# A change to a kernel

A Trainium2 kernel in Tile. Each change is traced through the code before it is run; then its result is given, and at the end why.

## The inputs

From the reference program:

~~~python
kernel_name = 'mk_gnn_preln_d1_gnn_r8_bad59f'
def setup_inputs(seed: int=0):
    np.random.seed(seed)
    _w = jnp.asarray
    def _rec_inputs():
        import jax
        import jax.numpy as jnp
        _gk = jax.random.key(seed)
        x = -0.0003713 + 1 * jax.random.normal(jax.random.fold_in(_gk, 1), (12500, 256), jnp.float32)
        src = jax.random.randint(jax.random.fold_in(_gk, 2), (200000,), 0, 12500, jnp.int32)
        dst = jnp.minimum((12500 * jax.random.uniform(jax.random.fold_in(_gk, 3), (200000,)) ** 2.0).astype(jnp.int32), 99999)
        _o = jnp.argsort(dst, stable=True)
        src = src[_o]
        dst = dst[_o]
        return (x, src, dst)
    x, src, dst = _rec_inputs()
    def _L0_gnn_setup():
        import jax, jax.numpy as jnp
        import numpy as np
        N, HID, HEADS = (6250, 256, 8)
        D = HID // HEADS
        E = 100000
        def _gnn_layer(x, edge_index, Wq, bq, Wk, bk, Wv, bv, Wskip, bskip, gamma, beta):
            n = x.shape[0]
            src, dst = (edge_index[0], edge_index[1])
            q = (x @ Wq + bq).reshape(n, HEADS, D)
            k = (x @ Wk + bk).reshape(n, HEADS, D)
            v = (x @ Wv + bv).reshape(n, HEADS, D)
            logits = jnp.einsum('ehd,ehd->eh', q[dst], k[src]) / jnp.sqrt(jnp.float32(D))
            seg_max = jax.ops.segment_max(logits, dst, num_segments=n)
            expv = jnp.exp(logits - seg_max[dst])
            denom = jax.ops.segment_sum(expv, dst, num_segments=n)
            attn = expv / denom[dst]
            agg = jax.ops.segment_sum(attn[:, :, None] * v[src], dst, num_segments=n)
            out = agg.reshape(n, HID) + (x @ Wskip + bskip)
            h = jax.nn.gelu(out, approximate=False)
            y = x + h
            mu = jnp.mean(y, axis=-1, keepdims=True)
            var = jnp.var(y, axis=-1, keepdims=True)
            return (y - mu) / jnp.sqrt(var + 1e-05) * gamma + beta
        key = jax.random.key(seed)
        ks = jax.random.split(key, 12)
        s = 0.02
        x = jax.random.normal(ks[0], (N, HID), dtype=jnp.float32)
        edge_index = jax.random.randint(ks[1], (2, E), 0, N, dtype=jnp.int64)
        Wq = jax.random.normal(ks[2], (HID, HID), dtype=jnp.float32) * s
        bq = jnp.zeros((HID,), dtype=jnp.float32)
        Wk = jax.random.normal(ks[3], (HID, HID), dtype=jnp.float32) * s
        bk = jnp.zeros((HID,), dtype=jnp.float32)
        Wv = jax.random.normal(ks[4], (HID, HID), dtype=jnp.float32) * s
        bv = jnp.zeros((HID,), dtype=jnp.float32)
        Wskip = jax.random.normal(ks[5], (HID, HID), dtype=jnp.float32) * s
        bskip = jnp.zeros((HID,), dtype=jnp.float32)
        gamma = jnp.ones((HID,), dtype=jnp.float32)
        beta = jnp.zeros((HID,), dtype=jnp.float32)
        return {'x': x, 'edge_index': edge_index, 'Wq': Wq, 'bq': bq, 'Wk': Wk, 'bk': bk, 'Wv': Wv, 'bv': bv, 'Wskip': Wskip, 'bskip': bskip, 'gamma': gamma, 'beta': beta}
    _L0_gnn_all = _L0_gnn_setup()
    _L0_gnn_in = {k: v for k, v in _L0_gnn_all.items() if k in ('Wq', 'bq', 'Wk', 'bk', 'Wv', 'bv', 'Wskip', 'bskip', 'gamma', 'beta')}
    del _L0_gnn_all
    return {'x': x, 'src': src, 'dst': dst, 'L0_gnn_Wq': _L0_gnn_in['Wq'], 'L0_gnn_bq': _L0_gnn_in['bq'], 'L0_gnn_Wk': _L0_gnn_in['Wk'], 'L0_gnn_bk': _L0_gnn_in['bk'], 'L0_gnn_Wv': _L0_gnn_in['Wv'], 'L0_gnn_bv': _L0_gnn_in['bv'], 'L0_gnn_Wskip': _L0_gnn_in['Wskip'], 'L0_gnn_bskip': _L0_gnn_in['bskip'], 'L0_gnn_gamma': _L0_gnn_in['gamma'], 'L0_gnn_beta': _L0_gnn_in['beta']}
~~~

## The kernel

This version passes the check below. Parts that the changes do not touch are left out, as marked.

~~~python
import math
from contextlib import ExitStack
import concourse.bass as bass
import concourse.tile as tile
from concourse import mybir
from concourse._compat import with_exitstack
from concourse.bass import ds
from concourse.masks import make_identity
F32 = mybir.dt.float32
BF16 = mybir.dt.bfloat16
I32 = mybir.dt.int32
AF = mybir.ActivationFunctionType
# ... lines 13 to 17 left out
P = 128
HEADS = 8
# ... lines 20 to 22 left out
S = 8
K = 3
CH = K * P
# ... lines 26 to 39 left out
def gnn_kernel(ctx: ExitStack, tc: tile.TileContext, x, src, dst, Wq, bq, Wk, bk, Wv, bv,
               Wskip, bskip, gamma, beta, out):
    nc = tc.nc
    N, HID = x.shape
    E = src.shape[0]
    D = HID // HEADS
    KC = HID // P
    SUMS = HEADS * (D + 1)
    KV = 2 * HID
    NBLK = N // P + 1
    NP = NBLK * P
    NB = next(n for n in (7, 6, 5, 4, 3, 2, 1) if NBLK % n == 0)
# ... lines 52 to 70 left out
    def weights(t, w):
        return nc.sync.dma_start(t, w.rearrange("(c p) n -> p c n", p=P))
# ... lines 73 to 75 left out
    def pieces(b3, b, scale, places=range(2)):
        with tc.tile_pool(name="pcs", bufs=1) as pool:
# ... lines 78 to 98 left out
    def transposed(pool, psum, h):
        ps = psum.tile([P, KC, P], F32, name="ps_t")
        for c in range(KC):
            nc.tensor.transpose(ps[:, c, :], h[:, c * P:(c + 1) * P], ident)
        hT = pool.tile([P, KC, P], F32, name="hT")
# ... lines 104 to 114 left out
    def project(between):
# ... lines 116 to 123 left out
        with tc.tile_pool(name="proj_c", bufs=1) as cpool, \
                tc.tile_pool(name="proj", bufs=2) as pool, \
                tc.tile_pool(name="proj_ps", bufs=2, space=PSUM) as psum:
            def load(b0, n):
                xt = pool.tile([P, 6, HID], F32, name="x_in", bufs=3)[:, :n, :]
# ... lines 129 to 146 left out
            def prepare(g):
# ... lines 148 to 151 left out
                xt = x_in[g]
# ... lines 153 to 174 left out
            for g, (b0, n) in enumerate(zip(starts, sizes)):
# ... lines 176 to 197 left out
                for b in range(n):
                    hT, turned = transposed(pool, psum, h[:, b, :])
# ... lines 200 to 211 left out
    def queries(q_tab):
        with tc.tile_pool(name="qry", bufs=2) as pool, \
                tc.tile_pool(name="qry_ps", bufs=2, space=PSUM) as psum:
            for b in range(NBLK):
                h = pool.tile([P, HID], F32, name="h_q")
                nc.sync.dma_start(h, h_tab[b * P:(b + 1) * P, :])
                hT, _ = transposed(pool, psum, h)
# ... lines 219 to 226 left out
    def finish(pool, psum, n, xt, sums, weights, h, b_s, bet, o):
# ... lines 228 to 233 left out
        for b in range(n):
            hT, _ = transposed(pool, psum, h[:, b, :])
# ... lines 236 to 253 left out
    NST = -(-(LEN + LEN // 128) // (CH - 1))
# ... lines 255 to 271 left out
    with tc.tile_pool(name="pln", bufs=1) as pool, tc.tile_pool(name="pln_e", bufs=1) as ep, \
            tc.tile_pool(name="pln_ps", bufs=1, space=PSUM) as psum:
        at = []
# ... lines 275 to 286 left out
    with branch.Else():
# ... lines 288 to 291 left out
        with tc.tile_pool(name="gfin", bufs=2) as pool, \
                tc.tile_pool(name="gfin_c", bufs=1) as cpool, \
                tc.tile_pool(name="gfin_ps", bufs=2, space=PSUM) as psum:
# ... lines 295 to 298 left out
            for b0 in range(0, NBLK, NB):
                xt = pool.tile([P, NB, HID], F32, name="x_f")
                sums = pool.tile([P, NB, SUMS], F32, name="sums")
# ... lines 302 to 311 left out
                for t, tab, w in ((sums, gtab, SUMS), (h, h_tab, HID)):
                    nc.sync.dma_start(t, tab[b0 * P:(b0 + NB) * P, :w]
                                      .rearrange("(b p) d -> p b d", p=P))
                s4 = sums.rearrange("p b (h d) -> p b h d", h=HEADS)
                finish(pool, psum, NB, xt, s4[:, :, :, :D], s4[:, :, :, D], h, b_s, bet, o)
# ... lines 317 to 344 left out
def early_rows(tc, pool, psum, src, n, NST, ident, late):
# ... lines 346 to 348 left out
    nc.sync.dma_start(rows_i, bass.AP(tensor=src.tensor,
                                      offset=src.offset + EARLY * STEP + (K - 1) * P - 1,
# ... lines 351 to 353 left out
    ps = psum.tile([P, K, NST], F32, name="ps_i")
    late(nc.tensor.transpose(ps[:, 0, :n], rows_f, ident[:n, :n]))
    at = pool.tile([P, n], I32, name="rows_at")
    nc.vector.tensor_copy(at, ps[:, 0, :n])
    return at
def gather_early(nc, pool, x, at, x_early):
    n, _, HID = x_early.shape
# ... lines 361 to 371 left out
def make_plan(tc, pool, ep, psum, src, dst, N, LEN, NST, SLACK, NT, dram, ident, flag, idx, d0_row,
              slot_row, e_tab, pen_tab, products, early):
# ... lines 374 to 397 left out
    gathers = early()
# ... lines 399 to 421 left out
    step = pool.tile([NST, 1], F32, name="step")
    nc.gpsimd.iota(step, pattern=[[0, 1]], base=0, channel_multiplier=STEP,
                   allow_small_or_imprecise_dtypes=True)
    at = pool.tile([NST, S], F32, name="at_f")
# ... lines 426 to 441 left out
    for s in range(S):
        ps = psum.tile([P, K, NST], F32, name="ps_i")
        for j in range(K):
# ... lines 445 to 458 left out
    turn = pool.tile([NST, S], F32, name="turn")
    nc.vector.tensor_tensor(turn, df[:, :, CH - 1], last, op=OP.min)
    nc.vector.tensor_sub(turn, turn, d0)
# ... lines 462 to 466 left out
    line = pool.tile([1, 2, S], F32, name="line")
# ... lines 468 to 498 left out
    nc.vector.tensor_scalar(full, done, float(P), None, op0=OP.is_ge)
# ... lines 500 to 550 left out
    ps = psum.tile([1, 3, P], F32, name="ps_w")
# ... lines 552 to 566 left out
    slot = pool.tile([NST, CH], F32, name="slot_n")
    nc.gpsimd.iota(slot, pattern=[[1, CH]], base=0, channel_multiplier=0,
                   allow_small_or_imprecise_dtypes=True)
# ... lines 570 to 586 left out
    pen = pool.tile([NST, S, CH + 1], F32, name="pen", tag="sch")
    nc.vector.memset(pen[:, :, 0:1], -BIG)
    nc.vector.memset(pen[:, :, CH:], -BIG)
    nc.vector.tensor_tensor(pen[:, :, 1:CH], dl[:, :, 1:], dl[:, :, :CH - 1], op=OP.is_equal)
    nc.vector.tensor_scalar(pen[:, :, 1:CH], pen[:, :, 1:CH], BIG, -BIG, op0=OP.mult,
                            op1=OP.add)
    for i in range(2):
        nc.gpsimd.dma_start(pen_tab[:, i], pen)
# ... lines 595 to 602 left out
    row(5, lambda t: nc.vector.tensor_tensor(t, dl, turn[:, :, None].to_broadcast([NST, S, CH]),
# ... lines 604 to 613 left out
    ps = psum.tile([2, P], F32, name="ps_w")
# ... lines 615 to 628 left out
def make_near(tc, near, near_n, late):
    nc = tc.nc
    wide = S * WN
    with tc.tile_pool(name="near", bufs=1) as pool:
# ... lines 633 to 687 left out
def walk_streams(tc, N, HID, NST, KL, many, ident, idx, d0_row, slot_row, near, near_n, e_tab, pen_tab, h_tab,
# ... lines 689 to 691 left out
    KV = kv_tab.shape[1]
    SUMS = HID + HEADS
    D = HID // HEADS
    SH = S * HEADS
    KC = HID // P
# ... lines 697 to 700 left out
    def keep(ins):
        before = latest.get(ins.ins.engine)
        if before is not None:
            tc.add_manual_dep(ins.ins, before, mybir.DependencyInfo(
                mybir.DependencyClass.NoSync, mybir.DependencyReason.DATA), reason="kept order")
        latest[ins.ins.engine] = ins.ins.name
        return ins
    def loaded(a, most):
        return nc.values_load_multi_w_load_instructions(
            a, engines=[SP], min_val=0, max_val=most,
            skip_runtime_bounds_check_because=IN_RANGE)[1]
    class Pair:
        own, depth = "", 2
        def __init__(self, pool, m, ps_h, ps_o, keep):
            self.pool, self.m, self.ps_h, self.ps_o, self.keep = pool, m, ps_h, ps_o, keep
        def places(self):
# ... lines 717 to 726 stand in the diff
            rows = loaded(slot_row[0:1, self.m, 2:4], S * NT - P)
            for b, (node, row) in enumerate(zip(nodes, rows)):
                self.keep(nc.sync.dma_start(self.sums[:, b, :], tab[ds(row, P), :]))
                self.keep(nc.sync.dma_start(self.x[:, b, :], x[ds(node, P), :]))
                self.keep(nc.sync.dma_start(self.h[:, b, :], h_tab[ds(node, P), :]))
        def divisors(self):
            self.den = self.pool.tile([P, 2, HEADS], F32, name="den")
            self.keep(nc.vector.tensor_scalar(self.den, self.sums[:, :, :HEADS], 1e-30, None,
                                              op0=OP.max))
            self.keep(nc.vector.reciprocal(self.den, self.den))
        def turn(self):
            ps = self.ps_h()
            for b in range(2):
# ... lines 740 to 748 stand in the diff
                self.den[:, :, :, None].to_broadcast([P, 2, HEADS, D])))
        def skip(self):
            self.ps = self.ps_o()
            self.keep(nc.tensor.matmul(self.ps, one_row, b_s3, start=True, stop=False,
                                       skip_group_check=True))
            for b in range(2):
                for c in range(KC):
                    self.keep(nc.tensor.matmul(self.ps[:, b, :], self.hT[:, b, c, :], w_s[:, c, :],
                                               start=False, stop=False, skip_group_check=True))
# ... lines 758 to 763 left out
        def stats(self):
            self.keep(nc.vector.tensor_add(self.g, self.g, self.h))
            st = self.pool.tile([P, 2, 6], F32, name="st")
            self.mv = self.pool.tile([P, 2, 2], F32, name="mv" + self.own, bufs=self.depth)
            for b in range(2):
                self.keep(nc.vector.bn_stats(st[:, b, :], self.g[:, b, :]))
            for b in range(2):
                self.keep(nc.vector.bn_aggr(self.mv[:, b, :], st[:, b, :]))
        def root(self):
            self.rstd = self.pool.tile([P, 2], F32, name="rstd" + self.own, bufs=self.depth)
            self.keep(nc.scalar.activation(self.rstd, self.mv[:, :, 1], AF.Sqrt, bias=eps))
# ... lines 775 to 795 left out
        def store(self, b):
            if b == 0 and not self.own:
                self.nodes = loaded(slot_row[0:1, self.m, 0:2], N - P)
            self.keep(nc.sync.dma_start(out[ds(self.nodes[b], P), :], self.y[:, b, :]))
    class Last(Pair):
        own, depth = "_l", 4
        def __init__(self, pool, m, room, ps_h, ps_o, keep):
            Pair.__init__(self, pool, m, ps_h, ps_o, keep)
            self.room = room
        def places(self):
            room = self.room
            self.sums = room[:, :2 * SUMS].rearrange("p (b d) -> p b d", b=2)
# ... lines 808 to 815 stand in the diff
            for b, node in enumerate(self.nodes):
                self.keep(nc.sync.dma_start(self.x[:, b, :], x[ds(node, P), :]))
                self.keep(nc.sync.dma_start(self.h[:, b, :], h_tab[ds(node, P), :]))
        def find_sums(self):
            self.rows = loaded(slot_row[0:1, self.m, 2:4], S * NT - P)
        def fetch_sums(self):
            for b, row in enumerate(self.rows):
                self.keep(nc.sync.dma_start(self.sums[:, b, :], tab[ds(row, P), :]))
    rest = []
    with ExitStack() as es:
# ... lines 826 to 832 stand in the diff
        work = pool_of("work", 2)
        fin = pool_of("fin", 2)
        qe_ps = pool_of("qe_ps", 2, space=PSUM)
        hot_ps = pool_of("hot_ps", 2, space=PSUM)
        xt_ps = pool_of("xt_ps", 1, space=PSUM)
        ag_ps = pool_of("ag_ps", 1, space=PSUM)
        ones = one.tile([P, 1], F32, name="ones")
        nc.vector.memset(ones, 1.0)
        low0 = one.tile([SH, 1], F32, name="low0")
# ... lines 842 to 851 left out
        def table_of(function):
            keep(nc.scalar.activation(dummy[:, 1:2], dummy[:, 0:1], function))
        def tiles_of(c):
            return KL if c == NST - 1 else K
        step = [dict() for _ in range(NST + 3)]
        def where(s):
            return (0, NARROW[s], WNN) if s in NARROW else (s // 2 - 1, s % 2 * WN, WN)
        def prefetch(c):
            g = step[c]
            g["et"] = early.tile([6 * S, CH], BF16, name="et")
# ... lines 862 to 873 stand in the diff
        def turn_windows(c, part):
            g = step[c]
            tiles = (range(1), range(1, 3))[part]
            ps = hot_ps.tile([P, 2, KC, P], F32, name="ps_hot")[:, :len(tiles)]
            for b, i in enumerate(tiles):
                for k in range(KC):
                    keep(nc.tensor.transpose(ps[:, b, k, :], g["hw"][:, i, k * P:(k + 1) * P],
                                             ident))
            g["hwT"] = hold.tile([P, 2, KC, P], F32, name="hwT", bufs=1)[:, :len(tiles)]
            keep(nc.scalar.copy(g["hwT"], ps))
        def queries(c, part):
            g = step[c]
            if part == 0:
                g["qw"] = hold.tile([P, 3, HID], F32, name="qw")
# ... lines 888 to 892 left out
            for b in range(n):
                for k in range(KC):
                    keep(nc.tensor.matmul(ps[:, b, :], g["hwT"][:, b, k, :], w_q[:, k, :],
                                          start=False, stop=k == KC - 1, skip_group_check=True))
            keep(nc.scalar.copy(g["qw"][:, tiles, :], ps))
        def gather(c, j):
            t = gath.tile([P, S, KV], F32, name="kv")
            for s in range(1 if is_early(c) and j == K - 1 else 0, S):
# ... lines 901 to 903 left out
            step[c].setdefault("kv", []).append(t)
        def gather_next(c, j):
            if c + 2 < NST and j < tiles_of(c + 2):
                gather(c + 2, j)
        def is_early(c):
            return EARLY <= c < NST - 1
        def early_fetch(c):
            if is_early(c):
                step[c]["xe"] = hold.tile([P, HID], F32, name="xe")
                keep(nc.sync.dma_start(step[c]["xe"], x_early[c - EARLY]))
        def early_stats(c):
            g = step[c]
            st = hold.tile([P, 6], F32, name="st_e")
            g["mv"] = hold.tile([P, 2], F32, name="mv_e")
            g["rs"] = hold.tile([P, 2], F32, name="rs_e")
            keep(nc.vector.bn_stats(st, g["xe"]))
            keep(nc.vector.bn_aggr(g["mv"], st))
        def early_root(c):
            g = step[c]
            keep(nc.scalar.activation(g["rs"][:, 0:1], g["mv"][:, 1:2], AF.Sqrt, bias=eps))
        def early_normal(c):
            g = step[c]
            keep(nc.vector.reciprocal(g["rs"][:, 0:1], g["rs"][:, 0:1]))
            keep(nc.vector.scalar_tensor_tensor(g["rs"][:, 1:2], g["mv"][:, 0:1], -1.0,
                                                g["rs"][:, 0:1], op0=OP.mult, op1=OP.mult))
            keep(nc.scalar.activation(g["xe"], g["xe"], AF.Relu, scale=g["rs"][:, 0:1],
                                      bias=g["rs"][:, 1:2]))
        def early_turn(c):
            g = step[c]
            ps = hot_ps.tile([P, 2, KC, P], F32, name="ps_hot")[:, 0]
            for k in range(KC):
                keep(nc.tensor.transpose(ps[:, k, :], g["xe"][:, k * P:(k + 1) * P], ident))
            g["xT"] = hold.tile([P, KC, P], F32, name="xT_e", bufs=1)
            keep(nc.scalar.copy(g["xT"], ps))
        def early_project(c):
            g = step[c]
            ps = hot_ps.tile([P, 2 * HID], F32, name="ps_hot")
            keep(nc.tensor.matmul(ps, one_row, b_kv3.rearrange("o b d -> o (b d)"), start=True,
                                  stop=False, skip_group_check=True))
            for k in range(KC):
                keep(nc.tensor.matmul(ps, g["xT"][:, k, :], w_kv[:, k, :], start=False,
                                      stop=k == KC - 1, skip_group_check=True))
            keep(nc.scalar.copy(g["kv"][K - 1][:, 0, :], ps))
# ... lines 947 to 954 left out
        def hot_n(c, j):
            n = near_n.shape[1]
            if j == 0:
                step[c]["to_n"] = hot.tile([P, K, n], F32, name="to_n", bufs=1)
            ps = hot_ps.tile([P, S * WN], F32, name="ps_hot")[:, :n]
            keep(nc.tensor.matmul(ps, step[c]["et"][:, j * P:(j + 1) * P], near_n, start=True,
                                  stop=True))
            keep(nc.scalar.activation(step[c]["to_n"][:, j, :], ps, AF.Relu, scale=-1.0,
                                      bias=ones))
        def spread(c, j, half):
            g = step[c]
            ps = qe_ps.tile([P, 2, 2, HID], F32, name="ps_qe")
            for a in range(2):
                for b in range(2):
                    r = slice(b * WN, (b + 1) * WN)
                    keep(nc.tensor.matmul(ps[:, b, a, :],
                                          g["to_e"][r, 2 * half + a, j * P:(j + 1) * P],
                                          g["qw"][r, (half + a) * half, :], start=True, stop=True))
            g["qe", half] = ps
        def times(c, j, half):
            g = step[c]
            k = g["kv"][j][:, 4 * half:4 * half + 4, :HID].rearrange("p (a b) d -> p a b d", a=2)
            keep(nc.vector.tensor_tensor(k, g["qe", half].rearrange("p b a d -> p a b d"), k,
                                         op=OP.mult))
        def total(c, j):
            g = step[c]
            if j == 0:
                g["L"] = work.tile([P, K, SH], F32, name="L")
            keep(nc.vector.tensor_reduce(g["L"][:, j, :].rearrange("p (s h) -> p s h", s=S),
                                         g["kv"][j][:, :, :HID].rearrange(
                                             "p s (h d) -> p s h d", h=HEADS),
                                         AX.X, OP.add))
        def turn(c, j):
            g = step[c]
            if j == 0:
                g["xt"] = xt_ps.tile([P, 512], F32, name="ps_x")
            keep(nc.tensor.transpose(g["xt"][:SH, j * P:(j + 1) * P], g["L"][:, j, :], ident))
            if j == 0:
                keep(nc.scalar.copy(g["xt"][:SH, 0:1],
                                    low0 if c == 0 else step[c - 1]["M"][:, CH - 1:]))
        def maxima(c):
            g = step[c]
            n = tiles_of(c) * P
            X, R, pen = g["xt"][:SH, :n], g["xt"][SH:, :n], g["pen"]
            M = g["M"] = work.tile([SH, CH], F32, name="M")[:, :n]
            W = g["W"] = work.tile([SH, CH], F32, name="W", bufs=1)[:, :n]
            keep(nc.vector.tensor_tensor_scan(R, pen[:SH, :n], X, -BIG, op0=OP.add, op1=OP.max))
            keep(nc.vector.tensor_tensor_scan(mirrored(M, 0, n), mirrored(pen[SH:, :], 1, n),
                                              mirrored(R, 0, n), -BIG, op0=OP.add, op1=OP.max))
            keep(nc.vector.tensor_tensor(W, X, M, op=OP.subtract))
# ... lines 1005 to 1018 stand in the diff
                                    g["w"][:, j, :].rearrange("p (s h) -> p s h", s=S)))
        def weigh(c, j):
            g = step[c]
            t = g["vw"][j]
            wj = g["w"][:, j, :].rearrange("p (s h) -> p s h", s=S)
            keep(nc.vector.tensor_tensor(
                t[:, :, HEADS:].rearrange("p s (h d) -> p s h d", h=HEADS),
                wj[:, :, :, None].to_broadcast([P, S, HEADS, D]),
                g["kv"][j][:, :, HID:].rearrange("p s (h d) -> p s h d", h=HEADS), op=OP.mult))
            if j == 0:
                keep(nc.vector.tensor_tensor(t[:, :, :HEADS], wj, wden[c % 2], op=OP.mult))
        def add_up(c, i, tiles=range(K)):
            g = step[c]
            streams = [s for s in range(S) if where(s)[0] == i]
            if tiles[0] == 0:
                g["ps", i] = (hot_ps.tile([P, 2 * HID], F32, name="ps_hot")
                              if i == 1 or i == 2 and c > NST - 3 else
                              ag_ps.tile([P, 2 * HID], F32, name="ps_a"))[:, :SUMS]
            ps = g["ps", i]
            for j in tiles:
                for s in streams:
                    _, at, w = where(s)
                    keep(nc.tensor.matmul(ps[at:at + w, :],
                                          g["to_n"][:, j, i * P + at:i * P + at + w],
                                          g["vw"][j][:, s, :], start=j == 0,
                                          stop=j == tiles_of(c) - 1, skip_group_check=True))
            if tiles[-1] < tiles_of(c) - 1:
                return
            if i == 0:
                g["sums"] = work.tile([P, 3, SUMS], F32, name="sums_w", bufs=1)
                g["nodes"] = nodes(c)
            keep(nc.scalar.copy(g["sums"][:, i, :], ps))
            if c + 1 < NST:
                for s in streams:
                    at = where(s)[1]
                    keep(nc.scalar.copy(step[c + 1]["kv"][0][0:1, s, HID - HEADS:],
                                        ps[at:at + 1, :]))
            for s in streams:
                _, at, w = where(s)
                keep(nc.sync.dma_start(table[s, ds(g["nodes"][s], USED[w]), :],
                                       g["sums"][at + 1:at + 1 + USED[w], i, :]))
        due = {}
        for m in range(NPAIR):
            due.setdefault(min(NST, FIN_FIRST + m * FIN_RATE // 32), []).append(m)
        assert all(len(ms) == 1 for c, ms in due.items() if c < NST)
        rest = due.get(NST - 1, []) + due.get(NST, [])
        extra = [m for m in rest if m >= SURE]
        rest = [m for m in rest if m < SURE]
        prefetch(0)
# ... lines 1068 to 1089 stand in the diff
            hot_e(1, i)
        for j in range(K - 1):
            for half in range(2):
                times(0, j, half)
                spread(0, j + 1, half)
            total(0, j)
            if j == 0:
                nc.vector.memset(step[0]["kv"][0][0:1, :, HID - HEADS:], 0.0)
            turn(0, j)
        assert len(rest) <= 4
        lasts, banks = [], {}
        def room(i):
            if i % 2 == 0:
                room.tile = gath.tile([P, S, KV], F32, name="kv").rearrange("p s d -> p (s d)")
            half = S * KV // 2
            return room.tile[:, i % 2 * half:i % 2 * half + half]
# ... lines 1106 to 1111 left out
        def last(i):
            if i < len(rest):
                lasts.append(Last(fin, rest[i], room(i),
                                  lambda: hot_ps.tile([P, 2, KC, P], F32, name="ps_hot"),
                                  bank(i), keep))
                lasts[i].fetch_rows()
        pair = before = None
        for c in range(NST - 1):
            pair_next = None
            if c in due:
                pair_next = Pair(fin, due[c][0],
                                 lambda: hot_ps.tile([P, 2, KC, P], F32, name="ps_hot"),
# ... lines 1124 to 1146 stand in the diff
                pair.turn()
                pair.divisors()
# ... lines 1149 to 1168 stand in the diff
                before.store(1)
            if c == NST - 2:
                for i in range(4):
                    last(i)
            if pair:
                pair.add()
            if c + 2 < NST:
# ... lines 1176 to 1227 stand in the diff
        c = NST - 1
        for j in range(tiles_of(c)):
            if tiles_of(c) == K and j < 2:
                times(c, K - 1, j)
            hot_n(c, j)
            if tiles_of(c) == K and j == 1:
                total(c, K - 1)
        if tiles_of(c) == K:
            turn(c, K - 1)
        maxima(c)
        if pair:
            table_of(AF.Gelu)
            pair.divisors()
            pair.divide()
        if before:
            before.factors()
        turn_back(c)
        weights(c)
        weigh(c, 0)
        if pair:
            pair.add()
            pair.gelu()
        if before:
            before.normal()
            before.shifted()
        for p in lasts[:1]:
            p.turn()
        for j in range(1, tiles_of(c) - 1):
            weigh(c, j)
        for i in range(3):
            add_up(c, i, range(tiles_of(c) - 1))
        weigh(c, tiles_of(c) - 1)
        for p in lasts:
            p.find_sums()
        for i in range(3):
            add_up(c, i, range(tiles_of(c) - 1, tiles_of(c)))
        for p in lasts[:1]:
            p.skip()
        if before:
            before.scale()
        for p in lasts:
            p.fetch_sums()
        if pair:
            pair.stats()
            pair.root()
            pair.factors()
            pair.normal()
            pair.shifted()
            pair.scale()
            table_of(AF.Gelu)
        for p in lasts[1:]:
            p.turn()
            p.skip()
        for p in (before, pair):
            if p:
                p.store(0)
                p.store(1)
# ... lines 1285 to 1289 left out
        table_of(AF.Sqrt)
        for i in range(len(lasts) + 2):
            if i < len(lasts):
                lasts[i].stats()
                lasts[i].root()
# ... lines 1295 to 1298 left out
            if i > 1:
                lasts[i - 2].scale()
                lasts[i - 2].store(0)
                lasts[i - 2].store(1)
        if extra:
            with tc.If(many > 0):
                for m in extra:
                    p = Pair(fin, m, lambda: hot_ps.tile([P, 2, KC, P], F32, name="ps_hot"),
                             lambda: ag_ps.tile([P, 2 * HID], F32, name="ps_a").rearrange(
                                 "p (b d) -> p b d", b=2), lambda ins: ins)
                    for stage in (p.fetch, p.turn, p.skip, p.divisors, p.divide, p.add, p.gelu,
                                  p.stats, p.root, p.factors, p.normal, p.shifted, p.scale):
                        stage()
                    for b in range(2):
                        p.store(b)
def walk_partitions(tc, src, dst, N, NP, HID, ident, flag, q_tab, kv_tab, table, dram):
    nc = tc.nc
    E = src.shape[0]
    KV = kv_tab.shape[1]
    D = HID // HEADS
    SUMS = HID + HEADS
    ROW = SUMS + HEADS
    T = 8
# ... lines 1322 to 1325 left out
    SC = HEADS * (T + 1)
    sorted_d = dram.tile([P * C, 2], I32, name="sorted_d")
    walk = ExitStack()
    edge = walk.enter_context(tc.tile_pool(name="edge", bufs=1))
    dst_i = load_edges(nc, edge, dst, E, C, N, "dst_g")
    src_i = load_edges(nc, edge, src, E, C, 0, "src_g")
    with tc.tile_pool(name="zero", bufs=1) as pool:
# ... lines 1333 to 1339 left out
        nc.vector.memset(first0[:, :SUMS], 0.0)
        nc.vector.memset(first0[:, SUMS:], -BIG)
# ... lines 1342 to 1345 left out
    same = edge.tile([P, C], F32, name="same")
    slot = edge.tile([P, C], I32, name="slot")
    label = edge.tile([P, 2], F32, name="label")
    with tc.tile_pool(name="prep", bufs=1) as pool:
# ... lines 1350 to 1364 left out
    PEN = []
    for i in range(2):
        pen = edge.tile([P, SC + 1], F32, name=f"pen{i}")
        nc.vector.memset(pen, -BIG)
        PEN.append(pen)
    gath = walk.enter_context(tc.tile_pool(name="gath", bufs=3))
    acc = walk.enter_context(tc.tile_pool(name="acc", bufs=4))
    small = walk.enter_context(tc.tile_pool(name="small", bufs=3))
    loaded = {}
    def gather(c):
        qt = gath.tile([P, T, HID], F32, name="qt")
        kvt = gath.tile([P, T, KV], F32, name="kvt")
# ... lines 1377 to 1387 left out
    for c in range(NCHUNK):
# ... lines 1389 to 1391 left out
        X = small.tile([P, HEADS, T + 1], F32, name="X")
        if c:
            nc.scalar.copy(X[:, :, 0], prev_m[:, :, T])
# ... lines 1395 to 1399 left out
        pen = PEN[c % 2]
        nc.scalar.activation(
            pen[:, :SC].rearrange("p (h t) -> p h t", h=HEADS)[:, :, 1:],
            same[:, None, c * T:(c + 1) * T].to_broadcast([P, HEADS, T]), AF.Copy,
            scale=BIG, bias=-BIG)
        R = small.tile([P, HEADS, T + 1], F32, name="R")
        M = small.tile([P, HEADS, T + 1], F32, name="M")
        nc.vector.tensor_tensor_scan(R.rearrange("p h t -> p (h t)"), pen[:, :SC],
                                     X.rearrange("p h t -> p (h t)"), -BIG,
                                     op0=OP.add, op1=OP.max)
        nc.vector.tensor_tensor_scan(mirrored(M, 0, SC), mirrored(pen, 1, SC), mirrored(R, 0, SC),
                                     -BIG, op0=OP.add, op1=OP.max)
        W = small.tile([P, HEADS, T + 1], F32, name="W")
        nc.vector.tensor_sub(W, X, M)
        nc.scalar.activation(W, W, AF.Exp)
        A = acc.tile([P, T + 1, ROW], F32, name="A")
        if c:
            nc.vector.tensor_mul(heads(A[:, 0, :SUMS]), heads(prev_a[:, T, :SUMS]),
                                 W[:, :, 0:1].to_broadcast([P, HEADS, D + 1]))
        else:
            nc.vector.memset(A[:, 0, :SUMS], 0.0)
        a4 = A[:, 1:, :SUMS].rearrange("p t (h d) -> p t h d", h=HEADS)
        w3 = W[:, :, 1:].rearrange("p h t -> p t h")
# ... lines 1423 to 1425 left out
        nc.scalar.copy(a4[:, :, :, D], w3)
        nc.scalar.copy(A[:, 1:, SUMS:], M[:, :, 1:].rearrange("p h t -> p t h"))
        for j in range(T):
            t = c * T + j
            nc.vector.scalar_tensor_tensor(A[:, j + 1, :SUMS], A[:, j, :SUMS], same[:, t:t + 1],
                                           A[:, j + 1, :SUMS], op0=OP.mult, op1=OP.add)
# ... lines 1432 to 1440 left out
    with tc.tile_pool(name="mrg", bufs=1) as pool, \
            tc.tile_pool(name="mrg_ps", bufs=1, space=PSUM) as psum:
# ... lines 1443 to 1451 left out
        ps = psum.tile([P, 2, P], F32, name="ps_lab")
# ... lines 1453 to 1458 left out
        pen = pool.tile([P, 2, 2, P], F32, name="mpen")
        nc.vector.tensor_scalar(pen, eq, BIG, -BIG, op0=OP.mult, op1=OP.add)
        best = pool.tile([P, 2, 2, HEADS], F32, name="best")
        wide = pool.tile([P, HEADS, P], F32, name="wide")
        for j in range(2):
            mT = psum.tile([P, HEADS, P], F32, name="ps_m")
            for h in range(HEADS):
                nc.tensor.transpose(mT[:, h, :],
                                    part[j][:, SUMS + h:SUMS + h + 1].to_broadcast([P, P]), ident)
            for i in range(2):
                nc.vector.tensor_tensor(wide, mT, pen[:, i, j, None, :].to_broadcast([P, HEADS, P]),
# ... lines 1470 to 1472 left out
        scaled = pool.tile([P, 2, SUMS], F32, name="scaled")
        for i in range(2):
            nc.vector.tensor_max(fac[:, i], best[:, i, 0], best[:, i, 1])
            nc.vector.tensor_sub(fac[:, i], part[i][:, SUMS:], fac[:, i])
        nc.scalar.activation(fac, fac, AF.Exp)
        for i in range(2):
            nc.vector.tensor_mul(heads(scaled[:, i]), heads(part[i][:, :SUMS]),
                                 fac[:, i, :, None].to_broadcast([P, HEADS, D + 1]))
        tri = pool.tile([P, 2, P], F32, name="tri")
        step = pool.tile([P, P], F32, name="step")
        nc.gpsimd.iota(step, pattern=[[-1, P]], base=0, channel_multiplier=1,
                       allow_small_or_imprecise_dtypes=True)
# ... lines 1485 to 1487 left out
        before = pool.tile([P, 2, P], F32, name="before")
        for i in range(2):
            nc.vector.tensor_mul(before[:, 0], eq[:, i, 0], tri[:, i])
            nc.vector.tensor_mul(before[:, 1], eq[:, i, 1], tri[:, 0])
            nc.vector.tensor_reduce(prior[:, i:i + 1], before, AX.XY, OP.max)
# ... lines 1493 to 1496 left out
        for i in range(2):
            ps = psum.tile([P, SUMS], F32, name=f"ps_sum{i}")
# ... lines 1499 to 1501 left out
            nc.vector.tensor_copy(row[:, :SUMS], ps)
            nc.vector.memset(row[:, SUMS:], 0.0)
# ... lines 1504 to 1508 left out
def sort_edges(tc, src_i, dst_i, sorted_d, ident, nblk):
    nc = tc.nc
    C = dst_i.shape[1]
    with tc.tile_pool(name="srt", bufs=1) as one, tc.tile_pool(name="srt2", bufs=2) as two, \
            tc.tile_pool(name="srt_ps", bufs=1, space=PSUM) as psum:
# ... lines 1514 to 1516 left out
        step = one.tile([P, P], F32, name="s_step")
        nc.gpsimd.iota(step, pattern=[[1, P]], base=0, channel_multiplier=-1,
                       allow_small_or_imprecise_dtypes=True)
        above = one.tile([P, P], F32, name="above")
        below = one.tile([P, P], F32, name="below")
        nc.vector.tensor_scalar(above, step, 0.0, None, op0=OP.is_gt)
        nc.vector.tensor_scalar(below, step, 0.0, None, op0=OP.is_lt)
# ... lines 1524 to 1547 left out
        with tc.For_i(0, C, 1) as i:
            _, _, ps = one_hot(i)
# ... lines 1550 to 1552 left out
        nc.tensor.matmul(ps_a, above, base, start=True, stop=True)
# ... lines 1554 to 1560 left out
        with tc.For_i(0, C, 1) as i:
# ... lines 1562 to 1568 left out
            nc.scalar.copy(hlT, ps_t[:, 0, :])
# ... lines 1570 to 1578 left out
            at = two.tile([P, 1], I32, name="at")
            nc.vector.tensor_add(at, pos[:, 0:1], pos[:, 1:2])
            nc.vector.tensor_add(base, base, ps)
            pair = two.tile([P, 2], I32, name="pair")
            nc.vector.tensor_copy(pair[:, 0:1], src_i[:, ds(i, 1)])
            nc.vector.tensor_copy(pair[:, 1:2], dst_i[:, ds(i, 1)])
            nc.gpsimd.indirect_dma_start(
                out=sorted_d[:, :], out_offset=bass.IndirectOffsetOnAxis(ap=at[:, :1], axis=0),
                in_=pair, in_offset=None)
# ... lines 1588 to 1612 left out
~~~

## The check

Each version is built for the chip and then run in the instruction-level simulator with its race detector on. The run must end, and the outputs must be finite and agree with the reference within bounds. A version can fail by a data race, a semaphore race, a deadlock, NaN or inf, wrong values, a read of memory that it has not written, or a refusal by the build. The simulator fills memory that was never written with NaN and refuses most reads of bytes that still belong to an earlier tile. Tile gives a tile its slot at its first write; tiles of one tag take their slots in the order in which the code first writes them, while other ready work may be reordered; a deadlock over slots is found when the kernel is built.

## Change 1, to the kernel above

~~~diff
--- before.py
+++ after.py
@@ -717,10 +717,9 @@
             self.sums = self.pool.tile([P, 2, SUMS], F32, name="sums")
             self.x = self.pool.tile([P, 2, HID], F32, name="x_f")
             self.h = self.pool.tile([P, 2, HID], F32, name="h")
-            self.o = self.pool.tile([P, 2, HID], F32, name="o")
             self.g = self.sums.rearrange("p b d -> p (b d)")[:, :2 * HID].rearrange(
                 "p (b d) -> p b d", b=2)
-            self.y = self.o
+            self.y = self.x
         def fetch(self):
             self.places()
             nodes = loaded(slot_row[0:1, self.m, 0:2], N - P)
@@ -740,9 +739,12 @@
                 for c in range(KC):
                     self.keep(nc.tensor.transpose(ps[:, b, c, :], self.h[:, b, c * P:(c + 1) * P],
                                                   ident))
-            self.hT = self.pool.tile([P, 2, KC, P], F32, name="hT")
+            self.hT = self.pool.tile([P, 2, KC, P], F32, name="hT", bufs=1)
             self.keep(nc.scalar.copy(self.hT, ps))
+        def quotients(self):
+            self.o = self.pool.tile([P, 2, HID], F32, name="o", bufs=1)
         def divide(self):
+            self.quotients()
             self.keep(nc.vector.tensor_mul(
                 self.o.rearrange("p b (h d) -> p b h d", h=HEADS),
                 self.sums[:, :, HEADS:].rearrange("p b (h d) -> p b h d", h=HEADS),
@@ -808,8 +810,10 @@
             self.x = room[:, 2 * SUMS:2 * SUMS + 2 * HID].rearrange("p (b d) -> p b d", b=2)
             self.h = room[:, 2 * SUMS + 2 * HID:2 * SUMS + 4 * HID].rearrange(
                 "p (b d) -> p b d", b=2)
-            self.o = self.g = self.sums[:, :, HEADS:]
+            self.g = self.sums[:, :, HEADS:]
             self.y = self.x
+        def quotients(self):
+            self.o = self.g
         def fetch_rows(self):
             self.places()
             self.nodes = loaded(slot_row[0:1, self.m, 0:2], N - P)
@@ -826,7 +830,7 @@
         def pool_of(name, bufs, **kw):
             return es.enter_context(tc.tile_pool(name=name, bufs=bufs, **kw))
         one = pool_of("wk1", 1)
-        gath = pool_of("gath", 6)
+        gath = pool_of("gath", 5)
         early = pool_of("early", 3)
         hold = pool_of("hold", 2)
         hot = pool_of("hot", 2)
@@ -862,12 +866,12 @@
             keep(nc.sync.dma_start(g["et"], e_tab[c]))
         def penalties(c):
             g = step[c]
-            g["pen"] = early.tile([P, CH + 1], F32, name="pen", bufs=2)
+            g["pen"] = early.tile([P, CH + 1], F32, name="pen", bufs=1)
             keep(nc.sync.dma_start(g["pen"], bass.AP(
                 tensor=pen_tab.tensor, offset=pen_tab.offset + c * 2 * S * (CH + 1),
                 ap=[[CH + 1, 2 * S], [0, HEADS], [1, CH + 1]])))
         def windows(c):
-            hw = step[c]["hw"] = hold.tile([P, 3, HID], F32, name="hw")
+            hw = step[c]["hw"] = hold.tile([P, 3, HID], F32, name="hw", bufs=1)
             for s, node in enumerate(nodes(c)):
                 i, at, w = where(s)
                 keep(nc.sync.dma_start(hw[at:at + w, i, :], h_tab[ds(node, w), :]))
@@ -1005,14 +1009,16 @@
             keep(nc.scalar.activation(W, W, AF.Exp))
         def turn_back(c):
             g = step[c]
-            g["w"] = g["xt"][:, :K * SH].rearrange("p (k n) -> p k n", k=K)
-            for j in range(tiles_of(c)):
-                keep(nc.tensor.transpose(g["w"][:, j, :], g["W"][:, j * P:(j + 1) * P],
+            n = tiles_of(c)
+            ps = g["xt"][:, :K * SH].rearrange("p (k n) -> p k n", k=K)
+            for j in range(n):
+                keep(nc.tensor.transpose(ps[:, j, :], g["W"][:, j * P:(j + 1) * P],
                                          ident[:SH, :SH]))
+            g["w"] = work.tile([P, K, SH], F32, name="w", bufs=1)
+            keep(nc.scalar.copy(g["w"][:, :n, :], ps[:, :n, :]))
         def weights(c):
             g = step[c]
-            g["vw"] = [work.tile([P, S, SUMS], F32, name="vw", bufs=K - 1) for _ in range(K - 1)]
-            g["vw"] += [t[:, :, HID - HEADS:] for t in g["kv"][K - 1:]]
+            g["vw"] = [work.tile([P, S, SUMS], F32, name="vw", bufs=K) for _ in range(K)]
             keep(nc.scalar.copy(wden[c % 2][0:1], g["kv"][0][0:1, :, HID - HEADS:HID]))
             for j in range(1, tiles_of(c)):
                 keep(nc.scalar.copy(g["vw"][j][:, :, :HEADS],
@@ -1068,22 +1074,18 @@
         penalties(0)
         windows(0)
         prefetch(1)
-        penalties(1)
         for c in range(2):
             for j in range(tiles_of(c)):
                 gather(c, j)
-            if c == 0:
-                windows(1)
-                prefetch(2)
-        early_fetch(2)
         for i in range(S // 2):
             hot_e(0, i)
         for c in range(2):
             for part in range(2):
                 turn_windows(c, part)
                 queries(c, part)
+            windows(c + 1)
+            prefetch(2) if c == 0 else early_fetch(2)
             if c == 0:
-                windows(2)
                 for half in range(2):
                     spread(0, 0, half)
         for i in range(S // 2):
@@ -1124,23 +1126,33 @@
                                  lambda: ag_ps.tile([P, 2 * HID], F32, name="ps_a").rearrange(
                                      "p (b d) -> p b d", b=2),
                                  keep)
-            if c + 3 < NST:
-                windows(c + 3)
-            if is_early(c + 1):
-                early_normal(c + 1)
+            for half in range(2):
+                times(c, K - 1, half)
+                spread(c + 1, 0, half)
+            total(c, K - 1)
+            turn(c, K - 1)
+            if c:
+                weigh(c - 1, K - 1)
+                gather_next(c - 1, K - 1)
             if before:
                 before.factors()
                 before.normal()
-            for half in range(2):
-                times(c, K - 1, half)
-                spread(c + 1, 0, half)
-                hot_n(c, half)
-            total(c, K - 1)
-            hot_n(c, 2)
+            if is_early(c + 1):
+                early_normal(c + 1)
+            if c + 2 < NST:
+                turn_windows(c + 2, 0)
+            if c:
+                add_up(c - 1, 0, range(K - 1, K))
+                add_up(c - 1, 1)
+            maxima(c)
+            if c:
+                add_up(c - 1, 2)
+            turn_back(c)
+            for j in range(K):
+                hot_n(c, j)
+            weights(c)
             if before:
                 before.shifted()
-            turn(c, K - 1)
-            if before:
                 before.scale()
                 before.store(0)
             if pair:
@@ -1149,20 +1161,15 @@
                 pair.skip()
             if is_early(c + 1):
                 early_turn(c + 1)
-            if c + 2 < NST:
-                turn_windows(c + 2, 0)
-            maxima(c)
-            turn_back(c)
-            weights(c)
             for half in range(2):
                 times(c + 1, 0, half)
                 spread(c + 1, 1, half)
             total(c + 1, 0)
+            weigh(c, 0)
+            gather_next(c, 0)
             if pair:
                 table_of(AF.Gelu)
                 pair.divide()
-            weigh(c, 0)
-            gather_next(c, 0)
             if pair_next:
                 pair_next.fetch()
             if before:
@@ -1176,52 +1183,50 @@
                 queries(c + 2, 0)
             if pair:
                 pair.gelu()
-            if is_early(c + 1):
-                early_project(c + 1)
+            turn(c + 1, 0)
             if c + 2 < NST:
                 turn_windows(c + 2, 1)
                 hot_e(c + 2, 0)
                 queries(c + 2, 1)
                 for i in range(1, S // 2):
                     hot_e(c + 2, i)
-            weigh(c, 1)
-            gather_next(c, 1)
-            add_up(c, 0, range(K - 1))
-            weigh(c, 2)
-            if pair or is_early(c + 2):
-                table_of(AF.Sqrt)
-            add_up(c, 0, range(K - 1, K))
-            if c + 2 < NST:
-                penalties(c + 2)
-            if c + 3 < NST:
-                prefetch(c + 3)
-            early_fetch(c + 3)
-            add_up(c, 1)
-            turn(c + 1, 0)
-            add_up(c, 2)
-            gather_next(c, 2)
-            if c == NST - 2 and pair_next:
-                pair_next.turn()
-                pair_next.skip()
-            if is_early(c + 2):
-                early_stats(c + 2)
-            if pair:
-                pair.stats()
-            if is_early(c + 2):
-                early_root(c + 2)
-            if pair:
-                pair.root()
-            if pair or is_early(c + 2):
-                table_of(AF.Exp)
+            if is_early(c + 1):
+                early_project(c + 1)
             for half in range(2):
                 times(c + 1, 1, half)
                 if tiles_of(c + 1) == K:
                     spread(c + 1, K - 1, half)
             total(c + 1, 1)
-            if tiles_of(c + 1) < K:
-                turn(c + 1, 1)
-            if tiles_of(c + 1) == K:
-                turn(c + 1, 1)
+            turn(c + 1, 1)
+            weigh(c, 1)
+            gather_next(c, 1)
+            add_up(c, 0, range(K - 1))
+            penalties(c + 1)
+            if c + 3 < NST:
+                prefetch(c + 3)
+                windows(c + 3)
+            early_fetch(c + 3)
+            if c == NST - 2:
+                weigh(c, K - 1)
+                add_up(c, 0, range(K - 1, K))
+                add_up(c, 1)
+                if pair_next:
+                    pair_next.turn()
+                    pair_next.skip()
+            if pair or is_early(c + 2):
+                table_of(AF.Sqrt)
+            if pair:
+                pair.stats()
+            if is_early(c + 2):
+                early_stats(c + 2)
+            if pair:
+                pair.root()
+            if is_early(c + 2):
+                early_root(c + 2)
+            if pair or is_early(c + 2):
+                table_of(AF.Exp)
+            if c == NST - 2:
+                add_up(c, 2)
             before, pair = pair, pair_next
             if c > 1:
                 step[c - 2] = None
~~~

### Trace

1. The hunks in order.
- `Pair.places`: tile `o` is dropped and `y` becomes `x` (tag `x_f`, pool `fin`, 2 slots).
- `Pair.turn` and `divide`: `hT` and `o` get 1 slot each, with `o` made in `quotients`.
- `Last`: `quotients` sets `o = g`.
- `gath` goes from 6 to 5 slots, `pen` from 2 to 1, and `hw` from 2 to 1.
- `turn_back`: the weights go through `xt` (PSUM) into SBUF tile `w`, 1 slot.
- `weights`: `vw` is K tiles with K slots, no longer reusing `kv[2]`.
- The prologue and the main loop are reordered. `weigh(c, 2)` and the end of `add_up(c, ...)` move into iteration c+1.

2. Does `gath` with 5 slots hold? The prologue writes (0,0) to (0,2) and (1,0) to (1,2), six tiles. Tile (1,2) therefore waits for (0,0), whose last reader is `weigh(0, 0)` in iteration 0. Its own first printed reader is `times(1, 2, half)` in iteration 1. `early_project(c + 1)` writes `kv[K - 1]` after `weigh(c, 0)` in the code.
- Middle trip: `gather_next(c-1, 2)` makes (c+1,2) while (c,0..2) and (c+1,0..1) are live, so it waits for `weigh(c, 0)`.
- (c+2,0) waits for `weigh(c, 1)`, and (c+2,1) waits for `weigh(c+1-1, 2)` in iteration c+1, before `times(c+2, 1)`.

The printed lines form no cycle. The gather's issuing lines and `hot_e` are left out.

3. Do the two `room` tiles fit at c = NST-2? They take the slots of (c,0) and (c,1), released by `weigh(c, 0)` and `weigh(c, 1)` of the same iteration. The SP queue then stands at `fetch_rows`, ahead of `penalties(c + 1)`. Neither `weigh` needs that penalty tile, since only `maxima(NST-1)` reads it. Sums of c-1 were already issued to SP before this point. The wait ends.

4. `pen` with 1 slot: `penalties(c + 1)` follows `maxima(c)`, and `maxima(c + 1)` is in the next trip. `hw` with 1 slot: `windows(c + 3)` follows `turn_windows(c + 2, 1)`. In the prologue `windows(1)` follows both parts of `turn_windows(0, ...)`. `et` with 3 slots: `prefetch(c + 3)` needs et(c), last read by `hot_n(c, 2)` earlier in the trip. All three are ordered.

5. `w`, `vw`, `to_n`, `xt`. `turn_back(c)` writes w(c) after `weigh(c - 1, K - 1)`. `weights(c)` writes vw(c,1) and vw(c,2) after `add_up(c - 1, 2)`, the last reader of vw(c-1). `hot_n(c, 0)` takes `to_n` after that same call. `turn(c + 1, 0)` takes the only `xt` slot after the copy in `turn_back(c)`. The copy reads PSUM on ScalarE into SBUF in fp32, which is legal.

6. Is the carry still right? `add_up(c, i)` copies into `step[c + 1]["kv"][0][0:1, s, HID - HEADS:]`. `times(c + 1, 0)` and `total(c + 1, 0)` come earlier; `weights(c + 1)` and `weigh(c + 1, 0)` come later. `turn(c + 1, 0)` uses M(c), made by `maxima(c)`. Values hold.

7. The `ps_a` bank (1 slot): `add_up(c, 0, range(K - 1))` holds it across the trip boundary. Its closing call precedes `pair.skip()` in trip c+1, and `pair.gelu()` frees it before the next opening. At NST-2 `pair_next.skip()` takes it after `add_up(c, 0, ...)` has closed, and `add_up(c, 2)` uses `hot_ps`. No cycle.

8. Now `self.y = self.x`. Previously `x_f` was not the stored tile, because `store` read `o`. Now `store(b)` reads `self.y[:, b, :]`, so the `x_f` tile lives until `store(1)`. Where is `store(1)` relative to the next fetch? Each trip has `before.scale()`, `before.store(0)`, ..., `pair_next.fetch()`, then `if before:` `before.store(1)`. The fetch comes first.

9. Take three pairs due at t-2, t-1 and t. In trip t `before` is P(t-2), `pair` is P(t-1), and `pair_next` is P(t). Tag `x_f` has 2 slots, held by P(t-2) and P(t-1). P(t)'s `self.keep(nc.sync.dma_start(self.x[:, b, :], ...))` needs P(t-2)'s slot, so it waits for the DMA of `before.store(1)`. Both go through `keep` on SP, whose `add_manual_dep` places the store after the fetch. The store cannot be scheduled before the fetch, and the fetch cannot get a slot before the store: a cycle. With a gap at t-1, `pair` is None and the second slot is free.

10. Do three consecutive due steps occur? `FIN_FIRST`, `FIN_RATE`, `SURE` and the line setting LEN are left out, so a count must serve. Each pair stores 2 x 128 rows of 12500, so at least 49 pairs are needed. `assert len(rest) <= 4` puts at least 45 in the loop, if the conditional `extra` pairs are not counted on. With 25000 edges per stream, NST = ceil((25000 + 195) / 383) = 66, so c runs 0 to 64. The assertion allows one pair per step. Avoiding three in a row allows at most two steps in three, 44 of 65, and `FIN_FIRST` above 0 lowers that. So a run of three is forced under these readings.

11. Do other `Pair` tiles meet the same cycle? `sums` (holding `g`) has its last printed uses up to `before.scale()`, ahead of the fetch. `h` is last read in `stats` one trip earlier. `hT` and `o` with 1 slot are written in `turn` and `divide` of one pair per trip, and the readers of `hT` come before the next `turn`. Only `x_f` has its last reader behind the fetch.

12. Weighing. The gather, window, penalty and weight changes close on printed lines. The lengthened life of `x_f` against `pair_next.fetch()` before `before.store(1)` makes a slot cycle on SP as soon as three pairs fall in consecutive steps. It is independent of timing and would be found while the kernel is built. The remaining doubt is the hidden due constants. The forecast is a deadlock.

Verdict before the run: it deadlocks (chance of passing: 17 in 100).

### Result

The version deadlocked.

~~~text
DeadlockException: Deadlock detected!
Tile x_f_6543 (needed by I-6556, InstDMACopy from kernel.py::729) is waiting for a slot of tag 'x_f' (without tag= or offset=, a tile's tag is its name) of pool 'fin' (bufs=2); all of that tag's slots are held by x_f_5832, x_f_6173.
Tile kv_6719 (needed by I-6722, InstDMACopy from kernel.py::905) is waiting for a slot of tag 'kv' (without tag= or offset=, a tile's tag is its name) of pool 'gath' (bufs=5); all of that tag's slots are held by kv_6144, kv_6250, kv_6348, kv_6514, kv_6621.
If the tiles on a line above must be live at the same time, raise bufs= for their tag or give some of them another tag.
  line 1614, in kernel: with _tile.TileContext(nc) as tc:
~~~

## Trying a fix

Steps 8 and 9 found this fault. `x_f_6543` is the third pair's tile, wanted by the copy at `kernel.py::729` in `fetch`; `x_f_5832` and `x_f_6173` are `before`'s and `pair`'s. The `kv_6719` line likely follows: SP, stopped there, never reaches `penalties(c + 1)`, which `maxima(c + 1)` and `weigh(c + 1, 0)` need.

~~~diff
--- before.py
+++ after.py
@@ -1171,8 +1171,8 @@
                 table_of(AF.Gelu)
                 pair.divide()
+            if before:
+                before.store(1)
             if pair_next:
                 pair_next.fetch()
-            if before:
-                before.store(1)
             if c == NST - 2:
                 for i in range(4):
~~~

With `before.store(1)` ahead of `pair_next.fetch()` on SP, the last reader of the oldest `x_f` tile is issued before its slot is wanted, so two slots suffice and no SBUF is added. `before.scale()` already precedes both. SP then reaches `penalties(c + 1)`, which should also free the `kv` chain. The doubt is a fault hidden so far: the `room` tiles at `NST - 2`, or a left-out line of the new order. A pass is likelier than not. Chance of passing: 77 in 100.

The patched version passed the check.

The pass confirms that no cycle is left on `x_f` with two slots, and that five `gath` slots and the `room` tiles build; it was not run on a chip. The patch cures the fault for the check and keeps the whole change. It gives up issuing the `sums`, `x` and `h` loads of `pair_next` ahead of the second store. A third `x_f` slot is another remedy; whether it fits in SBUF was not tried.

## Why change 1 failed

The deciding rule comes from the code and the message: `keep` fixes issue order on SP, and a tile's slot is free only after its last reader. In the first kernel the same order was safe because `store` read `self.o`, which the next pair first wrote in `divide`, one trip after its fetch and so behind that store.

On a chip. The build stops while the instructions are being ordered, so no program exists and nothing reaches a chip.

The trace in hindsight. The forecast was right, and steps 8 and 9 decided it. The result settles the doubt of step 10: two `x_f` tiles were held when a third was asked for. That step rested on left-out constants, on a LEN of 25000 and on leaving `extra` pairs out of the count; its 49, 66 and 44 recount correctly.

Step 11 is false in "in `turn` and `divide` of one pair per trip": at c = NST-2 the code also calls `pair_next.turn()`, so two turns can fall in that trip. `pair.skip()` reads the first `hT` before it, so no cycle follows. Step 1 is likewise too wide where it moves `weigh(c, 2)` and the end of `add_up` into iteration c+1: at c = NST-2 both stay in the same trip. Step 11's claim on `sums` up to `before.scale()` also rested on left-out lines.

Step 2 found no cycle for five `kv` slots, and the patched version, which keeps `gath` at 5, passed.

To carry over. When an output is moved into a tile that was only an input, recheck that the tile's last reader, here the store, is queued before the fetch that needs its slot wherever issue order is pinned, and count how many such tiles are live in consecutive steps.
